# A change to a kernel

A Trainium2 kernel in Tile. Each change is traced through the code before it is run; then its result is given, and at the end why.

## The inputs

From the reference program:

~~~python
kernel_name = 'mk_flamingo_gated_d1_seqx_r2_d109e3'
~~~

The reference program's inputs, by name, type and shape:

~~~text
x: float32 [8, 512, 2048]
ctx_4096: float32 [8, 512, 2048]
mask_Bx1x4096_ff1: float32 [8, 1, 2048]
g_xattn: float32 [1]
g_ffn: float32 [1]
L0_xattn_Wq: float32 [256, 512]
L0_xattn_bq: float32 [256]
L0_xattn_Wk: float32 [256, 512]
L0_xattn_bk: float32 [256]
L0_xattn_Wv: float32 [256, 512]
L0_xattn_bv: float32 [256]
L0_xattn_Wo: float32 [512, 256]
L0_xattn_bo: float32 [512]
L0_ffn_W_res: float32 [16, 2048]
L0_ffn_W_pre: float32 [4, 2048]
L0_ffn_W_post: float32 [4, 2048]
L0_ffn_H_res_base: float32 [4, 4]
L0_ffn_H_pre_base: float32 [4]
L0_ffn_H_post_base: float32 [4]
L0_ffn_gate: float32 [1]
L0_ffn_W_branch: float32 [512, 512]
~~~

## The kernel

This version passes the check below.

~~~python
import math
from contextlib import ExitStack
import concourse.bass as bass
import concourse.tile as tile
from concourse import mybir
from concourse.masks import make_identity
from concourse._compat import with_exitstack
F32 = mybir.dt.float32
F32R = mybir.dt.float32r
F16 = mybir.dt.float16
BF16 = mybir.dt.bfloat16
AF = mybir.ActivationFunctionType
ALU = mybir.AluOpType
AX = mybir.AxisListType
PSUM = bass.MemoryType.PSUM
DRAM = bass.MemoryType.DRAM
P = 128
D = 512
S = 2048
DK = 256
NH = 8
DH = 32
BLK = 512
NBLK = S // BLK
NP = BLK // P
SB = 256
NSB = BLK // SB
PSB = SB // P
NS = 3
NM = 24
EPS_LN = 1e-5
EPS_RMS = 1.1920929e-07
ITERS = 50
TAU = 0.1
QK_CAP = 4096.0
V_CAP = 32768.0
M_UNIT = 16384.0
NEG = 32768.0
W_CAP = 4096.0
@with_exitstack
def gated_xattn_mhc_kernel(
    ctx: ExitStack,
    tc: tile.TileContext,
    x: bass.AP,
    xT: bass.AP,
    cx: bass.AP,
    mask: bass.AP,
    g_x: bass.AP,
    g_f: bass.AP,
    wqkT: bass.AP,
    bqk: bass.AP,
    wvT: bass.AP,
    bv: bass.AP,
    woT: bass.AP,
    bo: bass.AP,
    wmT: bass.AP,
    base: bass.AP,
    gate: bass.AP,
    wb: bass.AP,
    out: bass.AP,
):
    nc = tc.nc
    V, A, G, T, SY = nc.vector, nc.scalar, nc.gpsimd, nc.tensor, nc.sync
    B = x.shape[0]
    NTOT = B * NBLK
    const = ctx.enter_context(tc.tile_pool(name="const", bufs=1))
    dram = ctx.enter_context(tc.tile_pool(name="dram", bufs=1, space=DRAM))
    def ctile(shape, dt, name):
        return const.tile(shape, dt, tag=name, name=name)
    ident = ctile([P, P], F32, "ident")
    make_identity(nc, ident)
    sel = ctile([P, 32], F32, "sel")
    for g in range(4):
        V.tensor_copy(sel[32 * g : 32 * g + 32, :], ident[32 * g : 32 * g + 32, 32 * g : 32 * g + 32])
    eps_ln = ctile([P, 1], F32, "eps_ln")
    V.memset(eps_ln, EPS_LN)
    eps_rms = ctile([P, 1], F32, "eps_rms")
    V.memset(eps_rms, EPS_RMS)
    onesb = ctile([P, P], F32, "onesb")
    V.memset(onesb, 1.0)
    WqkH = ctile([P, 4, 512], F16, "WqkH")
    WqkL = ctile([P, 4, 512], F16, "WqkL")
    WvH = ctile([P, 4, DK], F32R, "WvH")
    WvL = ctile([P, 4, DK], F32R, "WvL")
    WoH = ctile([P, 2, 512], F32R, "WoH")
    WoL = ctile([P, 2, 512], F32R, "WoL")
    WbH = ctile([P, 4, 512], F16, "WbH")
    WbL = ctile([P, 4, 512], F16, "WbL")
    Wm = ctile([P, 16, 32], F32, "Wm")
    wsum = ctile([P, NM], F32, "wsum")
    bqs = ctile([P, 4], F32, "bqs")
    bvr = ctile([2, DK], F32R, "bvr")
    ones2 = ctile([2, P], F32R, "ones2")
    bor = ctile([3, 512], F32R, "bor")
    cs3 = ctile([3, 2], F32, "cs3")
    base_t = ctile([P, NM], F32, "base_t")
    maskT = ctile([P, B * 16], F32, "maskT")
    esc = ctile([P, B * 16], F32, "esc")
    ebi = ctile([P, B * 16], F32, "ebi")
    kap = ctile([P, 1], F32, "kap")
    vl1 = ctile([P, 2], F32, "vl1")
    tgf = ctile([P, 1], F32, "tgf")
    sg = ctile([P, 2], F32, "sg")
    ibw = ctile([P, 1], F32, "ibw")
    eye4 = ctile([P, 16], F32, "eye4")
    mrow_d = dram.tile([3, B * S], F32, tag="mrow_d", name="mrow_d")
    mneg_d = dram.tile([1, B * S], F16, tag="mneg_d", name="mneg_d")
    brow_d = dram.tile([5, 512], F32, tag="brow_d", name="brow_d")
    QS = [ctile([99, NH, SB], F16, f"QS{i}") for i in range(NS)]
    KS = [ctile([99, NH, SB], F16, f"KS{i}") for i in range(NS)]
    with tc.tile_pool(name="set", bufs=1) as st, tc.tile_pool(name="setp", bufs=1, space=PSUM) as sp:
        def stile(shape, dt, name):
            return st.tile(shape, dt, tag=name, name=name)
        for val, rows in ((NEG, [t[96:97] for t in QS]), (-M_UNIT, [r for t in KS for r in (t[97:98], t[98:99])])):
            crow = stile([1, NH, SB], F16, f"crow{int(val)}")
            V.memset(crow, val)
            for r in rows:
                SY.dma_start(r, crow)
        gx = stile([P, 1], F32, "gx")
        SY.dma_start(gx, g_x.partition_broadcast(P))
        gf = stile([P, 1], F32, "gf")
        SY.dma_start(gf, g_f.partition_broadcast(P))
        gt = stile([P, 1], F32, "gt")
        SY.dma_start(gt, gate.partition_broadcast(P))
        tgx = stile([P, 1], F32, "tgx")
        A.activation(tgx, gx, AF.Tanh)
        A.activation(tgf, gf, AF.Tanh)
        A.activation(sg[:, 0:1], gt, AF.Sigmoid)
        A.activation(sg[:, 1:2], gt, AF.Sigmoid, scale=-1.0)
        V.memset(eye4, 0.0)
        for i in range(4):
            V.tensor_copy(eye4[:, 5 * i : 5 * i + 1], onesb[:, 0:1])
        wq = stile([P, 4, 512], F32, "wq")
        SY.dma_start(wq, wqkT.rearrange("(c p) e -> p c e", p=P))
        bb = stile([P, 512], F32, "bb")
        SY.dma_start(bb, bqk.partition_broadcast(P))
        wab = stile([P, 4, 512], F32, "wab")
        V.scalar_tensor_tensor(wab, wq, -1.0, wq, ALU.mult, ALU.max)
        l1 = sp.tile([P, 512], F32, tag="l1", name="l1")
        for c in range(4):
            T.matmul(l1, onesb, wab[:, c, :], start=(c == 0), stop=(c == 3))
        bab = stile([P, 512], F32, "bab")
        V.scalar_tensor_tensor(bab, bb, -1.0, bb, ALU.mult, ALU.max)
        bnd = stile([P, 512], F32, "bnd")
        V.scalar_tensor_tensor(bnd, l1, math.sqrt(S), bab, ALU.mult, ALU.add)
        bmx = stile([P, 2], F32, "bmx")
        V.tensor_reduce(bmx, bnd.rearrange("p (t e) -> p t e", t=2), AX.X, ALU.max)
        V.tensor_scalar(bmx, bmx, 1e-18, 1.0 / QK_CAP, ALU.max, ALU.mult)
        al = stile([P, 2], F32, "al")
        V.reciprocal(al, bmx)
        V.tensor_tensor(kap, bmx[:, 0:1], bmx[:, 1:2], ALU.mult)
        V.tensor_scalar(kap, kap, 1.0 / math.sqrt(DH), None, ALU.mult)
        for c in range(4):
            for t in range(2):
                sl = slice(256 * t, 256 * t + 256)
                V.tensor_scalar(wq[:, c, sl], wq[:, c, sl], al[:, t : t + 1], None, ALU.mult)
        A.copy(WqkH, wq)
        V.tensor_tensor(WqkL, wq, WqkH, ALU.subtract)
        bcol = stile([P, 4], F32, "bcol")
        SY.dma_start(bcol, bqk.rearrange("(m p) -> p m", p=P))
        for t in range(2):
            V.tensor_scalar(bqs[:, 2 * t : 2 * t + 2], bcol[:, 2 * t : 2 * t + 2], al[:, t : t + 1], None, ALU.mult)
        wv = stile([P, 4, DK], F32, "wv")
        SY.dma_start(wv, wvT.rearrange("(c p) e -> p c e", p=P))
        A.copy(WvH, wv)
        V.tensor_tensor(WvL, wv, WvH.bitcast(F32), ALU.subtract)
        V.scalar_tensor_tensor(wab[:, :, :DK], wv, -1.0, wv, ALU.mult, ALU.max)
        lv = sp.tile([P, DK], F32, tag="lv", name="lv")
        for c in range(4):
            T.matmul(lv, onesb, wab[:, c, :DK], start=(c == 0), stop=(c == 3))
        V.tensor_reduce(vl1[:, 0:1], lv, AX.X, ALU.max)
        bvb = stile([P, DK], F32, "bvb")
        SY.dma_start(bvb, bv.partition_broadcast(P))
        V.tensor_reduce(vl1[:, 1:2], bvb, AX.X, ALU.max, apply_absolute_value=True)
        V.tensor_scalar(vl1, vl1, 1.0 / V_CAP, 1e-18, ALU.mult, ALU.add)
        bv1 = stile([1, DK], F32, "bv1")
        SY.dma_start(bv1, bv.rearrange("(o e) -> o e", o=1))
        bvh = stile([1, 2, 512], F32R, "bvh")
        V.tensor_copy(bvh[:, 0, :DK], bv1)
        V.tensor_tensor(bvh[:, 1, :DK], bv1, bvh[:, 0, :DK].bitcast(F32), ALU.subtract)
        for t in range(2):
            SY.dma_start(brow_d[t : t + 1, :DK], bvh[:, t, :DK].bitcast(F32))
        SY.dma_start(bvr.bitcast(F32), brow_d[0:2, :DK])
        V.tensor_copy(ones2, onesb[0:2, :])
        wo = stile([P, 2, 512], F32, "wo")
        SY.dma_start(wo, woT.rearrange("(c p) d -> p c d", p=P))
        V.tensor_scalar(wo, wo, tgx, None, ALU.mult)
        A.copy(WoH, wo)
        V.tensor_tensor(WoL, wo, WoH.bitcast(F32), ALU.subtract)
        bo32 = stile([1, 512], F32, "bo32")
        SY.dma_start(bo32, bo.rearrange("(o e) -> o e", o=1))
        V.tensor_scalar(bo32, bo32, tgx[0:1, :], None, ALU.mult)
        boh = stile([1, 2, 512], F32R, "boh")
        V.tensor_copy(boh[:, 0, :], bo32)
        V.tensor_tensor(boh[:, 1, :], bo32, boh[:, 0, :].bitcast(F32), ALU.subtract)
        for t, r in ((0, 2), (1, 3), (0, 4)):
            SY.dma_start(brow_d[r : r + 1, :], boh[:, t, :].bitcast(F32))
        SY.dma_start(bor.bitcast(F32), brow_d[2:5, :])
        wbr = stile([P, 4, 512], F32, "wbr")
        SY.dma_start(wbr, wb.rearrange("(c p) e -> p c e", p=P))
        wmx = stile([P, 1], F32, "wmx")
        V.tensor_reduce(wmx, wbr.rearrange("p c e -> p (c e)"), AX.X, ALU.max, apply_absolute_value=True)
        wms = sp.tile([P, 1], F32, tag="wms", name="wms")
        T.matmul(wms, onesb, wmx, start=True, stop=True)
        V.tensor_scalar(ibw, wms, 1e-18, 1.0 / W_CAP, ALU.max, ALU.mult)
        sbw = stile([P, 1], F32, "sbw")
        V.reciprocal(sbw, ibw)
        V.tensor_scalar(wbr, wbr, sbw, None, ALU.mult)
        A.copy(WbH, wbr)
        V.tensor_tensor(WbL, wbr, WbH, ALU.subtract)
        V.memset(Wm, 0.0)
        V.memset(Wm[:, :, NM : NM + 1], 1.0)
        SY.dma_start(Wm[:, :, 0:NM], wmT.rearrange("(c p) m -> p c m", p=P))
        ws = sp.tile([P, 32], F32, tag="ws", name="ws")
        for k in range(16):
            T.matmul(ws, onesb, Wm[:, k, :], start=(k == 0), stop=(k == 15))
        A.copy(wsum, ws[:, :NM])
        SY.dma_start(base_t, base.partition_broadcast(P))
        V.memset(cs3[:, 0:1], 1.0)
        V.tensor_copy(cs3[:, 1:2], ident[0:3, 2:3])
        V.tensor_tensor(cs3[:, 0:1], cs3[:, 0:1], cs3[:, 1:2], ALU.subtract)
        mk = stile([B, S], F32, "mk")
        SY.dma_start(mk, mask)
        mh = stile([B, 2, S], F32R, "mh")
        V.tensor_copy(mh[:, 0, :], mk)
        V.tensor_tensor(mh[:, 1, :], mk, mh[:, 0, :].bitcast(F32), ALU.subtract)
        for r, t in ((0, 0), (1, 0), (2, 1)):
            SY.dma_start(mrow_d[r : r + 1, :].rearrange("o (b s) -> (o b) s", b=B), mh[:, t, :].bitcast(F32))
        on = stile([B, S], F32, "on")
        V.tensor_scalar(on, mk, 0.0, None, ALU.is_gt)
        ng = stile([B, S], F16, "ng")
        V.tensor_scalar(ng, on, 1.0, NEG, ALU.subtract, ALU.mult)
        SY.dma_start(mneg_d.rearrange("o (b s) -> (o b) s", b=B), ng)
        mkt = stile([B * 16, P], F32, "mkt")
        SY.dma_start(mkt, mask.rearrange("b (k w) -> (b k) w", w=P))
        mT = sp.tile([P, B * 16], F32, tag="mT", name="mT")
        T.transpose(mT, mkt, ident[: B * 16, : B * 16])
        V.tensor_copy(maskT, mT)
        onT = stile([P, B * 16], F32, "onT")
        V.tensor_scalar(onT, maskT, 0.0, None, ALU.is_gt)
        anp = sp.tile([P, B * 16], F32, tag="anp", name="anp")
        T.matmul(anp, onesb, onT, start=True, stop=True)
        any_ = stile([P, B * 16], F32, "any_")
        V.tensor_scalar(any_, anp, 0.0, None, ALU.is_gt)
        V.tensor_scalar(esc, onT, kap, None, ALU.mult)
        V.tensor_tensor(ebi, onT, any_, ALU.subtract)
        V.tensor_scalar(ebi, ebi, 1e9, None, ALU.mult)
    xp_ = ctx.enter_context(tc.tile_pool(name="xp", bufs=4))
    lnp = ctx.enter_context(tc.tile_pool(name="lnp", bufs=3))
    xsp = ctx.enter_context(tc.tile_pool(name="xsp", bufs=2))
    xnp = ctx.enter_context(tc.tile_pool(name="xnp", bufs=2))
    xhp = ctx.enter_context(tc.tile_pool(name="xhp", bufs=5))
    evp = ctx.enter_context(tc.tile_pool(name="evp", bufs=2))
    ctp = ctx.enter_context(tc.tile_pool(name="ctp", bufs=3))
    cth = ctx.enter_context(tc.tile_pool(name="cth", bufs=2))
    xtp = ctx.enter_context(tc.tile_pool(name="xtp", bufs=2))
    ep = ctx.enter_context(tc.tile_pool(name="ep", bufs=2))
    op_ = ctx.enter_context(tc.tile_pool(name="op", bufs=2))
    gp = ctx.enter_context(tc.tile_pool(name="gp", bufs=1))
    mp = ctx.enter_context(tc.tile_pool(name="mp", bufs=2))
    fp = ctx.enter_context(tc.tile_pool(name="fp", bufs=2))
    f1 = ctx.enter_context(tc.tile_pool(name="f1", bufs=1))
    skp = ctx.enter_context(tc.tile_pool(name="skp", bufs=1))
    qdp = ctx.enter_context(tc.tile_pool(name="qdp", bufs=3, space=DRAM))
    x1d = ctx.enter_context(tc.tile_pool(name="x1d", bufs=4, space=DRAM))
    ps_s = ctx.enter_context(tc.tile_pool(name="ps_s", bufs=2, space=PSUM))
    ps_p = ctx.enter_context(tc.tile_pool(name="ps_p", bufs=2, space=PSUM))
    ps_f = ctx.enter_context(tc.tile_pool(name="ps_f", bufs=1, space=PSUM))
    ps_t = ctx.enter_context(tc.tile_pool(name="ps_t", bufs=1, space=PSUM))
    NV = 4
    VH = [ctile([P, NH, 33], F16, f"VH{i}") for i in range(NV)]
    VL = [ctile([P, NH, 32], F16, f"VL{i}") for i in range(NV)]
    for t in VH:
        V.memset(t[:, :, 32:33], 1.0)
    sinv = [ctile([P, 2], F32, f"sinv{i}") for i in range(NV)]
    EXP_SET = "natural_log_exp_and_others"
    A.preload_act_table_set(EXP_SET)
    xtile = {}
    rawx = {}
    nmean = {}
    rstd1 = {}
    nb1 = {}
    sq2 = {}
    x1s = {}
    G4 = {}
    ob = {}
    def rsqrt(pool, v, eps, n, name):
        r = pool.tile([P, n], F32, tag=f"{name}_r", name=f"{name}_r")
        A.activation(r, v, AF.Ln, bias=eps)
        A.activation(r, r, AF.Exp, scale=-0.5)
        t = pool.tile([P, n], F32, tag=f"{name}_t", name=f"{name}_t")
        V.tensor_tensor(t, r, r, ALU.mult)
        u = pool.tile([P, n], F32, tag=f"{name}_u", name=f"{name}_u")
        V.scalar_tensor_tensor(u, v, eps, t, ALU.add, ALU.mult)
        V.tensor_scalar(u, u, -0.5, 1.5, ALU.mult, ALU.add)
        V.tensor_tensor(r, r, u, ALU.mult)
        return r
    def load_x(n):
        b, k = divmod(n, NBLK)
        t = xp_.tile([P, 4, BLK], F32, tag="xt", name="xt")
        SY.dma_start(t, x[b, :, k * BLK : (k + 1) * BLK].rearrange("(c p) s -> p c s", p=P))
        xtile[n] = t
    def stats(b):
        lg = ps_t.tile([P, 512], F32, tag="t", name="lgx")
        for k in range(16):
            xt_ = xtp.tile([P, 512], F32, tag="xTt", name="xTt")
            SY.dma_start(xt_, xT[b, k * P : (k + 1) * P, :])
            g = k % 4
            T.matmul(lg[32 * g : 32 * g + 32, :], Wm[:, k, :], xt_, start=(k < 4), stop=(k >= 12))
        lgs = xsp.tile([P, 512], F32, tag="xs", name="lgs")
        A.copy(lgs, lg)
        rp = ps_t.tile([P, 4, 32], F32, tag="t", name="rawp")
        for c in range(4):
            T.matmul(rp[:, c, :], lgs[:, c * P : (c + 1) * P], sel, start=True, stop=True)
        rw = lnp.tile([P, 4, 32], F32, tag="rawx", name="rawx")
        V.tensor_copy(rw, rp)
        rawx[b] = rw
        nm = lnp.tile([P, 4], F32, tag="nmean", name="nmean")
        V.tensor_scalar(nm, rw[:, :, NM], -1.0 / S, None, ALU.mult)
        nmean[b] = nm
        yield
        sq = lnp.tile([P, 4, 2], F32, tag="sq1", name="sq1")
        for c in range(4):
            for k in range(2):
                xs = xsp.tile([P, 1024], F32, tag="xs", name="xs")
                SY.dma_start(xs, x[b, c * P : (c + 1) * P, k * 1024 : (k + 1) * 1024])
                A.activation(xs, xs, AF.Square, bias=nm[:, c : c + 1], accum_out=sq[:, c, k : k + 1])
            if c == 1:
                yield
        var = lnp.tile([P, 4], F32, tag="var1", name="var1")
        V.tensor_tensor(var, sq[:, :, 0], sq[:, :, 1], ALU.add)
        V.tensor_scalar(var, var, 1.0 / S, None, ALU.mult)
        r = rsqrt(lnp, var, eps_ln, 4, "ln1")
        nb = lnp.tile([P, 4], F32, tag="nb1", name="nb1")
        V.tensor_tensor(nb, nm, r, ALU.mult)
        rstd1[b], nb1[b] = r, nb
        yield
    qds = {}
    def proj(n):
        b, k = divmod(n, NBLK)
        xt = xtile[n]
        hs, ls = [], []
        for c in range(4):
            xn = xnp.tile([P, BLK], F32, tag="xn", name="xn")
            G.tensor_scalar(xn, xt[:, c, :], rstd1[b][:, c : c + 1], nb1[b][:, c : c + 1], ALU.mult, ALU.add)
            h = xhp.tile([P, BLK], F16, tag="xh", name="xh")
            A.copy(h, xn)
            l = xhp.tile([P, BLK], F16, tag="xl", name="xl")
            G.tensor_tensor(l, xn, h, ALU.subtract)
            hs.append(h)
            ls.append(l)
        qd = qdp.tile([2, 4, 2, P, BLK], F16, tag="qd", name="qd")
        qds[n] = qd
        for m in range(4):
            ps = ps_p.tile([P, BLK], F32, tag="p", name="qk")
            ms = slice(m * P, (m + 1) * P)
            for c in range(4):
                T.matmul(ps, WqkH[:, c, ms], hs[c], start=(c == 0), stop=False)
                T.matmul(ps, WqkH[:, c, ms], ls[c], start=False, stop=False)
                T.matmul(ps, WqkL[:, c, ms], hs[c], start=False, stop=(c == 3))
            ev = evp.tile([P, 2, BLK], F16, tag="ev", name="ev")
            A.activation(ev[:, 0, :], ps, AF.Identity, bias=bqs[:, m : m + 1])
            V.scalar_tensor_tensor(ev[:, 1, :], ps, bqs[:, m : m + 1], ev[:, 0, :], ALU.add, ALU.subtract)
            SY.dma_start(qd[m // 2, 0:2, m % 2].rearrange("t p s -> p t s"), ev)
            yield
    def stack(m):
        n, j = divmod(m, NSB)
        i = m % NS
        qd = qds[n]
        for dst, side, parts in ((QS[i], 0, (0, 1, 0)), (KS[i], 1, (0, 0, 1))):
            for r, t in enumerate(parts):
                SY.dma_start(
                    dst[32 * r : 32 * r + 32, :, :],
                    qd[side, t, :, :, j * SB : (j + 1) * SB].rearrange("m (h r) s -> r (m h) s", r=DH),
                )
        off = n * BLK + j * SB
        SY.dma_start(KS[i][96:97, :, :], mneg_d[:, off : off + SB].unsqueeze(1).broadcast_to([1, NH, SB]))
    def vproj(t):
        b, p = divmod(t, 16)
        ct = ctp.tile([P, 4, P], F32, tag="ct", name="ct")
        SY.dma_start(ct, cx[b, :, p * P : (p + 1) * P].rearrange("(c p) s -> p c s", p=P))
        ch = cth.tile([P, 4, P], F32R, tag="ch", name="ch")
        am = cth.tile([P, 1], F32, tag="am", name="am")
        V.tensor_reduce(am, ct.rearrange("p c s -> p (c s)"), AX.X, ALU.max, apply_absolute_value=True)
        A.copy(ch, ct)
        cl = cth.tile([P, 4, P], F32R, tag="cl", name="cl")
        G.tensor_tensor(cl, ct, ch.bitcast(F32), ALU.subtract)
        ps = ps_p.tile([P, BLK], F32, tag="p", name="vp")
        amp = ps[:, DK : DK + 1]
        T.matmul(amp, onesb, am, start=True, stop=True)
        si = sinv[t % NV]
        V.tensor_scalar(si[:, 0:1], amp, vl1[:, 0:1], vl1[:, 1:2], ALU.mult, ALU.add)
        V.reciprocal(si[:, 1:2], si[:, 0:1])
        for c in range(4):
            T.matmul(ps[:, :DK], ch[:, c, :], WvH[:, c, :], start=(c == 0), stop=False)
            T.matmul(ps[:, :DK], ch[:, c, :], WvL[:, c, :], start=False, stop=False)
            T.matmul(ps[:, :DK], cl[:, c, :], WvH[:, c, :], start=False, stop=False)
        T.matmul(ps[:, :DK], ones2, bvr, start=False, stop=True)
        vv = ps[:, :DK].rearrange("p (h d) -> p h d", d=DH)
        vh = VH[t % NV][:, :, 0:32]
        A.activation(vh, vv, AF.Copy, scale=si[:, 1:2])
        V.scalar_tensor_tensor(VL[t % NV], vv, si[:, 1:2], vh, ALU.mult, ALU.subtract)
    mxs = {}
    def smax(t):
        m, p = divmod(t, PSB)
        q, kk = QS[m % NS], KS[m % NS]
        if p == 0:
            mxs[m] = mp.tile([P, NH, PSB], F32, tag="mx", name="mx")
        mx = mxs[m]
        sl = slice(p * P, (p + 1) * P)
        sc = ps_s.tile([P, NH, P], F32, tag="s", name="smax")
        for h in range(NH):
            T.matmul(sc[:, h, :], q[0:97, h, sl], kk[0:97, h, sl], start=True, stop=True)
        V.tensor_reduce(mx[:, :, p], sc, AX.X, ALU.max)
        if p < PSB - 1:
            return
        V.tensor_scalar(mx, mx, -NEG * M_UNIT, 1.0 / M_UNIT, ALU.max, ALU.mult)
        mt = sc[0 : NH * PSB, 0, :]
        T.transpose(mt, mx.rearrange("p h n -> p (h n)"), ident)
        mh = mp.tile([NH * PSB, 2, P], F16, tag="mh", name="mh")
        A.copy(mh[:, 0, :], mt)
        V.tensor_tensor(mh[:, 1, :], mt, mh[:, 0, :], ALU.subtract)
        for r in range(2):
            SY.dma_start(q[97 + r : 98 + r, :, :].rearrange("o h s -> o (h s)"), mh[:, r, :])
    es = {}
    def expo(t):
        m, p = divmod(t, PSB)
        q, kk = QS[m % NS], KS[m % NS]
        sl = slice(p * P, (p + 1) * P)
        sc = ps_s.tile([P, NH, P], F32, tag="s", name="sT")
        for h in range(NH):
            T.matmul(sc[:, h, :], kk[0:99, h, sl], q[0:99, h, sl], start=True, stop=True)
        e32 = ep.tile([P, NH, P], F32, tag="e32", name="e32")
        A.activation(e32, sc, AF.Exp, bias=ebi[:, t : t + 1], scale=esc[:, t : t + 1])
        eh = ep.tile([P, NH, P], F16, tag="eh", name="eh")
        A.activation(eh, sc, AF.Exp, bias=ebi[:, t : t + 1], scale=esc[:, t : t + 1])
        el = e32.rearrange("p h s -> p (h s)").bitcast(F16)[:, 0 : NH * P].rearrange("p (h s) -> p h s", h=NH)
        V.tensor_tensor(el, e32, eh, ALU.subtract)
        es[t] = (eh, el)
    def attv(t):
        n, p = divmod(t, NP)
        if p == 0:
            ob[n] = op_.tile([P, NP, DK + 1], F32, tag="o", name="o")
        o = ob[n]
        eh, el = es.pop(t)
        u = ps_t.tile([P, NH, 33], F32, tag="t", name="u")
        vh, vl = VH[t % NV], VL[t % NV]
        for h in range(NH):
            T.matmul(u[:, h, :], eh[:, h, :], vh[:, h, :], start=True, stop=False)
            T.matmul(u[:, h, 0:32], eh[:, h, :], vl[:, h, :], start=False, stop=False)
            T.matmul(u[:, h, :], el[:, h, :], vh[:, h, :], start=False, stop=True)
        r = mp.tile([P, NH], F32, tag="rc", name="rc")
        V.reciprocal(r, u[:, :, 32])
        V.scalar_tensor_tensor(
            o[:, p, 0:DK].rearrange("p (h d) -> p h d", d=DH),
            u[:, :, 0:32],
            sinv[t % NV][:, 0:1],
            r.unsqueeze(2).broadcast_to([P, NH, DH]),
            ALU.mult,
            ALU.mult,
        )
    def outp(n):
        b, k = divmod(n, NBLK)
        o = ob.pop(n)
        gi = A.activation(o[:, :, 0:DK], o[:, :, 0:DK], AF.Gelu)
        with tc.issue_after(gi.ins), tc.high_priority():
            A.preload_act_table_set(EXP_SET)
        j0 = n * NP
        for p in range(NP):
            G.tensor_scalar(o[:, p, 0:DK], o[:, p, 0:DK], maskT[:, j0 + p : j0 + p + 1], None, ALU.mult)
        G.tensor_copy(o[:, :, DK], maskT[:, j0 : j0 + NP])
        g4 = ps_t.tile([P, DK + 1], F32, tag="t", name="g4")
        for p in range(NP):
            T.matmul(g4[32 * p : 32 * p + 32, :], Wm[:, k * NP + p, :], o[:, p, :], start=True, stop=True)
        if k == 0:
            g4s = lnp.tile([P, DK + 1], F32, tag="g4s", name="g4s")
            V.tensor_copy(g4s, g4)
            G4[b] = g4s
        else:
            V.tensor_tensor(G4[b], g4, G4[b], ALU.add)
        mr = gp.tile([3, BLK], F32R, tag="mr", name="mr")
        SY.dma_start(mr.bitcast(F32), mrow_d[:, n * BLK : (n + 1) * BLK])
        ghs, gls = [], []
        for e in range(2):
            gt_ = ps_t.tile([P, BLK], F32, tag="t", name="gT")
            for p in range(NP):
                T.transpose(gt_[:, p * P : (p + 1) * P], o[:, p, e * P : (e + 1) * P], ident)
            gh = gp.tile([P, BLK], F32R, tag=f"gh{e}", name="gh")
            A.copy(gh, gt_)
            gl = gp.tile([P, BLK], F32R, tag=f"gl{e}", name="gl")
            V.tensor_tensor(gl, gt_, gh.bitcast(F32), ALU.subtract)
            ghs.append(gh)
            gls.append(gl)
        if k == 0:
            sq2[b] = lnp.tile([P, 4, NBLK], F32, tag="sq2", name="sq2")
            x1s[b] = x1d.tile([D, S], F32, tag="x1s", name="x1s")
        xt = xtile.pop(n)
        yield
        for c in range(4):
            ps = ps_p.tile([P, BLK], F32, tag="p", name="op")
            cs = slice(c * P, (c + 1) * P)
            for e in range(2):
                T.matmul(ps, WoH[:, e, cs], ghs[e], start=(e == 0), stop=False)
                T.matmul(ps, WoH[:, e, cs], gls[e], start=False, stop=False)
                T.matmul(ps, WoL[:, e, cs], ghs[e], start=False, stop=False)
            T.matmul(ps, bor[:, cs], mr, start=False, stop=True)
            V.tensor_tensor(xt[:, c, :], ps, xt[:, c, :], ALU.add)
            jk = f1.tile([P, BLK], BF16, tag="junk", name="junk2")
            A.activation(jk, xt[:, c, :], AF.Square, bias=nmean[b][:, c : c + 1], accum_out=sq2[b][:, c, k : k + 1])
            if c < 3:
                yield
        SY.dma_start(x1s[b][:, k * BLK : (k + 1) * BLK].rearrange("(c p) s -> p c s", p=P), xt)
    def ffn(bs):
        nb_ = len(bs)
        NT = 4 * nb_
        tg = ""
        raw = f1.tile([P, NT, 32], F32, tag="raw" + tg, name="raw")
        sqv = f1.tile([P, NT], F32, tag="sqv" + tg, name="sqv")
        m1 = f1.tile([P, NT], F32, tag="m1" + tg, name="m1")
        for bi, b in enumerate(bs):
            gtp = ps_f.tile([P, 3, 32], F32, tag="t", name="gtp")
            for e in range(2):
                T.matmul(gtp[:, e, :], G4[b][:, e * P : (e + 1) * P], sel, start=True, stop=True)
            T.matmul(gtp[0:3, 2, :], G4[b][:, DK : DK + 1].broadcast_to([P, 3]), sel, start=True, stop=True)
            gth = f1.tile([P, 2, 32], F32R, tag="gth", name="gth")
            V.tensor_copy(gth, gtp[:, 0:2, :])
            gtl = f1.tile([P, 2, 32], F32R, tag="gtl", name="gtl")
            V.tensor_tensor(gtl, gtp[:, 0:2, :], gth.bitcast(F32), ALU.subtract)
            ch3 = f1.tile([3, 32], F32R, tag="ch3", name="ch3")
            V.tensor_copy(ch3, gtp[0:3, 2, :])
            cl3 = f1.tile([3, 32], F32, tag="cl3", name="cl3")
            V.tensor_tensor(cl3, gtp[0:3, 2, :], ch3.bitcast(F32), ALU.subtract)
            V.tensor_scalar(cl3, cl3, cs3[:, 1:2], None, ALU.mult)
            c3 = f1.tile([3, 32], F32R, tag="c3", name="c3")
            V.scalar_tensor_tensor(c3, ch3.bitcast(F32), cs3[:, 0:1], cl3, ALU.mult, ALU.add)
            la = ps_f.tile([32, 512], F32, tag="t", name="la")
            for e in range(2):
                T.matmul(la, gth[:, e, :], WoH[:, e, :], start=(e == 0), stop=False)
                T.matmul(la, gth[:, e, :], WoL[:, e, :], start=False, stop=False)
                T.matmul(la, gtl[:, e, :], WoH[:, e, :], start=False, stop=False)
            T.matmul(la, c3, bor, start=False, stop=True)
            las = fp.tile([P, 512], F32, tag="xpre", name="las", bufs=1)[0:32, :]
            A.copy(las, la)
            lt = ps_f.tile([P, 4, 32], F32, tag="t", name="lt")
            for c in range(4):
                T.transpose(lt[:, c, :], las[:, c * P : (c + 1) * P], ident[:32, :32])
            V.tensor_tensor(raw[:, 4 * bi : 4 * bi + 4, :], lt, rawx[b], ALU.add)
            V.tensor_reduce(sqv[:, 4 * bi : 4 * bi + 4], sq2[b], AX.X, ALU.add)
            V.tensor_copy(m1[:, 4 * bi : 4 * bi + 4], nmean[b])
            yield
        def tl(n, name, shape=None):
            return skp.tile(shape or [P, NT, n], F32, tag=name + tg, name=name)
        mean = tl(1, "mean", [P, NT])
        V.tensor_scalar(mean, raw[:, :, NM], 1.0 / S, None, ALU.mult)
        dm = tl(1, "dm", [P, NT])
        V.tensor_tensor(dm, mean, m1, ALU.add)
        V.tensor_tensor(dm, dm, dm, ALU.mult)
        var = tl(1, "var", [P, NT])
        V.scalar_tensor_tensor(var, sqv, 1.0 / S, dm, ALU.mult, ALU.subtract)
        V.tensor_scalar(var, var, 0.0, None, ALU.max)
        rstd = rsqrt(skp, var, eps_ln, NT, "ln2" + tg)
        ms = tl(1, "ms", [P, NT])
        V.tensor_tensor(ms, rstd, rstd, ALU.mult)
        V.tensor_tensor(ms, ms, var, ALU.mult)
        rrms = rsqrt(skp, ms, eps_rms, NT, "rms" + tg)
        sc_ = tl(1, "sc_", [P, NT])
        V.tensor_tensor(sc_, rrms, rstd, ALU.mult)
        def bc(t, n):
            return t.unsqueeze(2).broadcast_to([P, NT, n])
        lg = tl(NM, "lg")
        V.tensor_tensor(lg, bc(mean, NM), wsum.unsqueeze(1).broadcast_to([P, NT, NM]), ALU.mult)
        V.tensor_tensor(lg, raw[:, :, 0:NM], lg, ALU.subtract)
        V.tensor_tensor(lg, lg, bc(sc_, NM), ALU.mult)
        V.tensor_tensor(lg, lg, base_t.unsqueeze(1).broadcast_to([P, NT, NM]), ALU.add)
        pp = lg[:, :, 16:24].rearrange("p n (w j) -> p n w j", j=4)
        mx = tl(2, "mx2")
        mxb = mx.unsqueeze(3).broadcast_to([P, NT, 2, 4])
        V.tensor_reduce(mx, pp, AX.X, ALU.max)
        hp = tl(8, "hp")
        hp4 = hp.rearrange("p n (w j) -> p n w j", j=4)
        b4 = lambda t: t.unsqueeze(2).broadcast_to([P, t.shape[1], 4])
        V.tensor_tensor(hp4, pp, mxb, ALU.subtract)
        A.activation(hp, hp, AF.Exp)
        V.tensor_reduce(mx, hp4, AX.X, ALU.add)
        V.reciprocal(mx, mx)
        V.tensor_tensor(hp4, hp4, mxb, ALU.mult)
        L = tl(16, "L")
        V.tensor_scalar(L, lg[:, :, 0:16], 1.0 / TAU, None, ALU.mult)
        E = tl(16, "E")
        sm = tl(4, "sm")
        rows = L.rearrange("p n (i j) -> p (n i) j", j=4)
        erow = E.rearrange("p n (i j) -> p (n i) j", j=4)
        smf = sm.rearrange("p n i -> p (n i)")
        L4 = L.rearrange("p n (i j) -> p n i j", j=4)
        E4 = E.rearrange("p n (i j) -> p n i j", j=4)
        colb = sm.unsqueeze(2).broadcast_to([P, NT, 4, 4])
        for it in range(ITERS):
            for ax in range(2):
                if it == 0:
                    if True:
                        V.tensor_reduce(sm if ax else smf, rows if ax == 0 else L4.rearrange("p n i j -> p n j i"), AX.X, ALU.max)
                    if ax == 0:
                        V.tensor_tensor(rows, rows, b4(smf), ALU.subtract)
                    else:
                        V.tensor_tensor(L4, L4, colb, ALU.subtract)
                A.activation(E, L, AF.Exp)
                if ax == 0:
                    V.tensor_reduce(smf, erow, AX.X, ALU.add)
                else:
                    V.tensor_reduce(sm, E4.rearrange("p n i j -> p n j i"), AX.X, ALU.add)
                A.activation(sm, sm, AF.Ln)
                if ax == 0:
                    V.tensor_tensor(rows, rows, b4(smf), ALU.subtract)
                else:
                    V.tensor_tensor(L4, L4, colb, ALU.subtract)
                yield
        A.activation(E, L, AF.Exp)
        V.tensor_scalar(E, E, sg[:, 0:1], None, ALU.mult)
        V.scalar_tensor_tensor(E, eye4.unsqueeze(1).broadcast_to([P, NT, 16]), sg[:, 1:2], E, ALU.mult, ALU.add)
        rt = tl(1, "rt", [P, NT])
        V.tensor_scalar(rt, rstd, tgf, None, ALU.mult)
        V.tensor_reduce(smf, erow, AX.X, ALU.add)
        V.tensor_tensor(sm, sm, bc(rt, 4), ALU.mult)
        nmn = tl(1, "nmn", [P, NT])
        V.tensor_scalar(nmn, mean, -1.0, None, ALU.mult)
        V.tensor_tensor(sm, sm, bc(nmn, 4), ALU.mult)
        V.tensor_tensor(E, E, bc(rt, 16), ALU.mult)
        V.tensor_tensor(E, E, eye4.unsqueeze(1).broadcast_to([P, NT, 16]), ALU.add)
        pre = tl(4, "pre")
        V.tensor_tensor(pre, hp[:, :, 0:4], bc(rstd, 4), ALU.mult)
        prc = tl(1, "prc", [P, NT])
        V.tensor_reduce(prc, pre, AX.X, ALU.add)
        V.tensor_tensor(prc, prc, nmn, ALU.mult)
        post = tl(4, "post")
        V.tensor_scalar(post, hp[:, :, 4:8], tgf, ibw, ALU.mult, ALU.mult)
        yield
        for bi, b in enumerate(bs):
            yield from mix(b, bi, (E, sm, pre, prc, post))
    def mix(b, bi, maps):
        E, cst, pre, prc, post = maps
        for c in range(4):
            n = 4 * bi + c
            x1 = []
            for j in range(4):
                t = fp.tile([P, 512], F32, tag="x1", name="x1", bufs=5)
                SY.dma_start(t, x1s[b][c * P : (c + 1) * P, 512 * j : 512 * j + 512])
                x1.append(t)
            xp = fp.tile([P, 512], F32, tag="xpre", name="xpre", bufs=1)
            A.activation(xp, x1[0], AF.Identity, scale=pre[:, n, 0:1], bias=prc[:, n : n + 1])
            for j in range(1, 4):
                V.scalar_tensor_tensor(xp, x1[j], pre[:, n, j : j + 1], xp, ALU.mult, ALU.add)
            pt = ps_f.tile([P, 4, P], F32, tag="t", name="xpT")
            for e in range(4):
                T.transpose(pt[:, e, :], xp[:, e * P : (e + 1) * P], ident)
            ph = fp.tile([P, 4, P], F16, tag="ph", name="ph", bufs=1)
            A.copy(ph, pt)
            pl = fp.tile([P, 4, P], F16, tag="pl", name="pl", bufs=1)
            V.tensor_tensor(pl, pt, ph, ALU.subtract)
            yield
            y = ps_f.tile([P, 512], F32, tag="t", name="y")
            for e in range(4):
                T.matmul(y, ph[:, e, :], WbH[:, e, :], start=(e == 0), stop=False)
                T.matmul(y, ph[:, e, :], WbL[:, e, :], start=False, stop=False)
                T.matmul(y, pl[:, e, :], WbH[:, e, :], start=False, stop=(e == 3))
            for i in range(4):
                w = fp.tile([P, 512], F32, tag="w", name="w")
                A.activation(w, x1[0], AF.Identity, scale=E[:, n, 4 * i : 4 * i + 1], bias=cst[:, n, i : i + 1])
                for j in range(1, 4):
                    V.scalar_tensor_tensor(w, x1[j], E[:, n, 4 * i + j : 4 * i + j + 1], w, ALU.mult, ALU.add)
                V.scalar_tensor_tensor(w, y, post[:, n, i : i + 1], w, ALU.mult, ALU.add)
                SY.dma_start(out[b, c * P : (c + 1) * P, 512 * i : 512 * i + 512], w)
                yield
    GROUPS = [tuple(range(i, min(i + 2, B))) for i in range(0, B - 2, 2)] + [(b,) for b in range(max(B - 2, 0), B)]
    LAST = {g[-1]: g for g in GROUPS}
    NT_ = NTOT * NP
    work = []
    def run(gen, steps=None):
        for _ in gen:
            pass
    run(stats(0))
    for n in range(min(2, NTOT)):
        load_x(n)
    run(proj(0))
    stack(0)
    vproj(0)
    stack(1)
    vproj(1)
    smax(0)
    smax(1)
    fillers = []
    ffns = []
    total = {}
    for t in range(NT_ + NP):
        n, p = divmod(t, NP)
        b, k = divmod(n, NBLK)
        if t < NT_:
            if p == 0:
                if n + 2 < NTOT:
                    load_x(n + 2)
                if n + 1 < NTOT:
                    pj = proj(n + 1)
                if k == 1 and b + 1 < B:
                    sgen = stats(b + 1)
            if n + 1 < NTOT:
                next(pj, None)
            expo(t)
        if t >= 1 and t - 1 < NT_:
            attv(t - 1)
        if p == 0 and 1 <= n <= NTOT:
            og = outp(n - 1)
            oi = n - 1
        if t + 2 < NT_:
            vproj(t + 2)
            if p == 1 and n + 1 < NTOT:
                run(pj)
                stack(NSB * (n + 1))
            if p == 3:
                stack(NSB * (n + 1) + 1)
            smax(t + 2)
        if b + 1 < B and k in (1, 2):
            next(sgen, None)
        if n >= 1:
            next(og, None)
            if p == 3:
                run(og)
                bb_ = oi // NBLK
                if oi % NBLK == NBLK - 1 and bb_ in LAST:
                    ffns.append(ffn(LAST[bb_]))
        for _ in range(5):
            while ffns and next(ffns[0], 0) == 0:
                ffns.pop(0)
    for f in ffns:
        run(f)
def _layout(inputs):
    import numpy as np
    a = {k: np.asarray(v) for k, v in inputs.items()}
    c = np.ascontiguousarray
    f = "L0_ffn_"
    t = "L0_xattn_"
    return {
        "x": c(a["x"]),
        "xT": c(a["x"].transpose(0, 2, 1)),
        "cx": c(a["ctx_4096"]),
        "mask": c(a["mask_Bx1x4096_ff1"].reshape(a["x"].shape[0], -1)),
        "g_x": c(a["g_xattn"]),
        "g_f": c(a["g_ffn"]),
        "wqkT": c(np.concatenate([a[t + "Wq"], a[t + "Wk"]], 0).T),
        "bqk": c(np.concatenate([a[t + "bq"], a[t + "bk"]], 0)),
        "wvT": c(a[t + "Wv"].T),
        "bv": c(a[t + "bv"]),
        "woT": c(a[t + "Wo"].T),
        "bo": c(a[t + "bo"]),
        "wmT": c(np.concatenate([a[f + "W_res"], a[f + "W_pre"], a[f + "W_post"]], 0).T),
        "base": c(np.concatenate([a[f + "H_res_base"].reshape(-1), a[f + "H_pre_base"], a[f + "H_post_base"]], 0)),
        "gate": c(a[f + "gate"]),
        "wb": c(a[f + "W_branch"]),
    }
def kernel(**inputs):
    import numpy as _np
    import concourse.bacc as _bacc
    import concourse.tile as _tile
    from concourse import mybir as _mybir
    from concourse.bass_utils import run_bass_kernel_spmd as _run
    nc = _bacc.Bacc("TRN2", target_bir_lowering=False, num_devices=1)
    arrays, args = {}, []
    for name, a in _layout(inputs).items():
        arrays[f"in_{name}_dram"] = a
        args.append(nc.dram_tensor(f"in_{name}_dram", a.shape, _mybir.dt.from_np(a.dtype), kind="ExternalInput").ap())
    shape = tuple(_np.asarray(inputs["x"]).shape)
    args.append(nc.dram_tensor("out_0_dram", shape, _mybir.dt.from_np(_np.dtype("float32")), kind="ExternalOutput").ap())
    with _tile.TileContext(nc) as tc:
        gated_xattn_mhc_kernel(tc, *args)
    r = _run(nc, [arrays], core_ids=[0])
    return r.results[0]["out_0_dram"]
~~~

## The check

Each version is built for the chip and then run in the instruction-level simulator with its race detector on. The run must end, and the outputs must be finite and agree with the reference within bounds. A version can fail by a data race, a semaphore race, a deadlock, NaN or inf, wrong values, a read of memory that it has not written, or a refusal by the build. The simulator fills memory that was never written with NaN and refuses most reads of bytes that still belong to an earlier tile. Tile gives a tile its slot at its first write; tiles of one tag take their slots in the order in which the code first writes them, while other ready work may be reordered; a deadlock over slots is found when the kernel is built.

## Change 1, to the kernel above

~~~diff
--- before.py
+++ after.py
@@ -245,15 +245,15 @@
         V.tensor_scalar(esc, onT, kap, None, ALU.mult)
         V.tensor_tensor(ebi, onT, any_, ALU.subtract)
         V.tensor_scalar(ebi, ebi, 1e9, None, ALU.mult)
-    xp_ = ctx.enter_context(tc.tile_pool(name="xp", bufs=4))
+    xp_ = ctx.enter_context(tc.tile_pool(name="xp", bufs=16))
     lnp = ctx.enter_context(tc.tile_pool(name="lnp", bufs=3))
     xsp = ctx.enter_context(tc.tile_pool(name="xsp", bufs=2))
     xnp = ctx.enter_context(tc.tile_pool(name="xnp", bufs=2))
     xhp = ctx.enter_context(tc.tile_pool(name="xhp", bufs=5))
     evp = ctx.enter_context(tc.tile_pool(name="evp", bufs=2))
-    ctp = ctx.enter_context(tc.tile_pool(name="ctp", bufs=3))
+    ctp = ctx.enter_context(tc.tile_pool(name="ctp", bufs=2))
     cth = ctx.enter_context(tc.tile_pool(name="cth", bufs=2))
-    xtp = ctx.enter_context(tc.tile_pool(name="xtp", bufs=2))
+    xtp = ctx.enter_context(tc.tile_pool(name="xtp", bufs=4))
     ep = ctx.enter_context(tc.tile_pool(name="ep", bufs=2))
     op_ = ctx.enter_context(tc.tile_pool(name="op", bufs=2))
     gp = ctx.enter_context(tc.tile_pool(name="gp", bufs=1))
@@ -297,18 +297,29 @@
         return r
     def load_x(n):
         b, k = divmod(n, NBLK)
-        t = xp_.tile([P, 4, BLK], F32, tag="xt", name="xt")
-        SY.dma_start(t, x[b, :, k * BLK : (k + 1) * BLK].rearrange("(c p) s -> p c s", p=P))
-        xtile[n] = t
+        xtile[n] = []
+        for c in range(4):
+            t = xp_.tile([P, BLK], F32, tag="xt", name="xt")
+            SY.dma_start(t, x[b, c * P : (c + 1) * P, k * BLK : (k + 1) * BLK])
+            xtile[n].append(t)
     def stats(b):
-        lg = ps_t.tile([P, 512], F32, tag="t", name="lgx")
-        for k in range(16):
-            xt_ = xtp.tile([P, 512], F32, tag="xTt", name="xTt")
-            SY.dma_start(xt_, xT[b, k * P : (k + 1) * P, :])
-            g = k % 4
-            T.matmul(lg[32 * g : 32 * g + 32, :], Wm[:, k, :], xt_, start=(k < 4), stop=(k >= 12))
-        lgs = xsp.tile([P, 512], F32, tag="xs", name="lgs")
-        A.copy(lgs, lg)
+        lgs = xsp.tile([P, 512], F32, tag="lgs", name="lgs", bufs=1)
+        for q4 in range(4):
+            xts = []
+            for g in range(4):
+                xt_ = xtp.tile([P, 512], F32, tag="xTt", name="xTt")
+                k = 4 * q4 + g
+                SY.dma_start(xt_, xT[b, k * P : (k + 1) * P, :])
+                xts.append(xt_)
+            yield
+            lg = ps_t.tile([P, 512], F32, tag="t", name="lgx")
+            for g in range(4):
+                T.matmul(lg[32 * g : 32 * g + 32, :], Wm[:, 4 * q4 + g, :], xts[g], start=True, stop=True)
+            if q4 == 0:
+                V.tensor_copy(lgs, lg)
+            else:
+                V.tensor_tensor(lgs, lg, lgs, ALU.add)
+            yield
         rp = ps_t.tile([P, 4, 32], F32, tag="t", name="rawp")
         for c in range(4):
             T.matmul(rp[:, c, :], lgs[:, c * P : (c + 1) * P], sel, start=True, stop=True)
@@ -322,11 +333,10 @@
         sq = lnp.tile([P, 4, 2], F32, tag="sq1", name="sq1")
         for c in range(4):
             for k in range(2):
-                xs = xsp.tile([P, 1024], F32, tag="xs", name="xs")
+                xs = xsp.tile([P, 1024], F32, tag="xs", name="xs", bufs=1)
                 SY.dma_start(xs, x[b, c * P : (c + 1) * P, k * 1024 : (k + 1) * 1024])
                 A.activation(xs, xs, AF.Square, bias=nm[:, c : c + 1], accum_out=sq[:, c, k : k + 1])
-            if c == 1:
-                yield
+            yield
         var = lnp.tile([P, 4], F32, tag="var1", name="var1")
         V.tensor_tensor(var, sq[:, :, 0], sq[:, :, 1], ALU.add)
         V.tensor_scalar(var, var, 1.0 / S, None, ALU.mult)
@@ -342,7 +352,7 @@
         hs, ls = [], []
         for c in range(4):
             xn = xnp.tile([P, BLK], F32, tag="xn", name="xn")
-            G.tensor_scalar(xn, xt[:, c, :], rstd1[b][:, c : c + 1], nb1[b][:, c : c + 1], ALU.mult, ALU.add)
+            G.tensor_scalar(xn, xt[c], rstd1[b][:, c : c + 1], nb1[b][:, c : c + 1], ALU.mult, ALU.add)
             h = xhp.tile([P, BLK], F16, tag="xh", name="xh")
             A.copy(h, xn)
             l = xhp.tile([P, BLK], F16, tag="xl", name="xl")
@@ -400,28 +410,23 @@
         vh = VH[t % NV][:, :, 0:32]
         A.activation(vh, vv, AF.Copy, scale=si[:, 1:2])
         V.scalar_tensor_tensor(VL[t % NV], vv, si[:, 1:2], vh, ALU.mult, ALU.subtract)
-    mxs = {}
     def smax(t):
         m, p = divmod(t, PSB)
         q, kk = QS[m % NS], KS[m % NS]
-        if p == 0:
-            mxs[m] = mp.tile([P, NH, PSB], F32, tag="mx", name="mx")
-        mx = mxs[m]
         sl = slice(p * P, (p + 1) * P)
         sc = ps_s.tile([P, NH, P], F32, tag="s", name="smax")
         for h in range(NH):
             T.matmul(sc[:, h, :], q[0:97, h, sl], kk[0:97, h, sl], start=True, stop=True)
-        V.tensor_reduce(mx[:, :, p], sc, AX.X, ALU.max)
-        if p < PSB - 1:
-            return
+        mx = mp.tile([P, NH], F32, tag="mx", name="mx")
+        V.tensor_reduce(mx, sc, AX.X, ALU.max)
         V.tensor_scalar(mx, mx, -NEG * M_UNIT, 1.0 / M_UNIT, ALU.max, ALU.mult)
-        mt = sc[0 : NH * PSB, 0, :]
-        T.transpose(mt, mx.rearrange("p h n -> p (h n)"), ident)
-        mh = mp.tile([NH * PSB, 2, P], F16, tag="mh", name="mh")
+        mt = sc[0:NH, 0, :]
+        T.transpose(mt, mx, ident)
+        mh = mp.tile([NH, 2, P], F16, tag="mh", name="mh")
         A.copy(mh[:, 0, :], mt)
         V.tensor_tensor(mh[:, 1, :], mt, mh[:, 0, :], ALU.subtract)
         for r in range(2):
-            SY.dma_start(q[97 + r : 98 + r, :, :].rearrange("o h s -> o (h s)"), mh[:, r, :])
+            SY.dma_start(q[97 + r : 98 + r, :, sl], mh[:, r, :])
     es = {}
     def expo(t):
         m, p = divmod(t, PSB)
@@ -473,7 +478,7 @@
         for p in range(NP):
             T.matmul(g4[32 * p : 32 * p + 32, :], Wm[:, k * NP + p, :], o[:, p, :], start=True, stop=True)
         if k == 0:
-            g4s = lnp.tile([P, DK + 1], F32, tag="g4s", name="g4s")
+            g4s = lnp.tile([P, DK + 1], F32, tag="g4s", name="g4s", bufs=2)
             V.tensor_copy(g4s, g4)
             G4[b] = g4s
         else:
@@ -504,50 +509,53 @@
                 T.matmul(ps, WoH[:, e, cs], gls[e], start=False, stop=False)
                 T.matmul(ps, WoL[:, e, cs], ghs[e], start=False, stop=False)
             T.matmul(ps, bor[:, cs], mr, start=False, stop=True)
-            V.tensor_tensor(xt[:, c, :], ps, xt[:, c, :], ALU.add)
+            V.tensor_tensor(xt[c], ps, xt[c], ALU.add)
             jk = f1.tile([P, BLK], BF16, tag="junk", name="junk2")
-            A.activation(jk, xt[:, c, :], AF.Square, bias=nmean[b][:, c : c + 1], accum_out=sq2[b][:, c, k : k + 1])
-            if c < 3:
-                yield
-        SY.dma_start(x1s[b][:, k * BLK : (k + 1) * BLK].rearrange("(c p) s -> p c s", p=P), xt)
+            A.activation(jk, xt[c], AF.Square, bias=nmean[b][:, c : c + 1], accum_out=sq2[b][:, c, k : k + 1])
+            SY.dma_start(x1s[b][cs, k * BLK : (k + 1) * BLK], xt[c])
+            yield
+    raws = {}
+    def rawmap(b):
+        gtp = ps_t.tile([P, 3, 32], F32, tag="t", name="gtp")
+        for e in range(2):
+            T.matmul(gtp[:, e, :], G4[b][:, e * P : (e + 1) * P], sel, start=True, stop=True)
+        T.matmul(gtp[0:3, 2, :], G4[b][:, DK : DK + 1].broadcast_to([P, 3]), sel, start=True, stop=True)
+        gth = f1.tile([P, 2, 32], F32R, tag="gth", name="gth")
+        V.tensor_copy(gth, gtp[:, 0:2, :])
+        gtl = f1.tile([P, 2, 32], F32R, tag="gtl", name="gtl")
+        V.tensor_tensor(gtl, gtp[:, 0:2, :], gth.bitcast(F32), ALU.subtract)
+        ch3 = f1.tile([3, 32], F32R, tag="ch3", name="ch3")
+        V.tensor_copy(ch3, gtp[0:3, 2, :])
+        cl3 = f1.tile([3, 32], F32, tag="cl3", name="cl3")
+        V.tensor_tensor(cl3, gtp[0:3, 2, :], ch3.bitcast(F32), ALU.subtract)
+        V.tensor_scalar(cl3, cl3, cs3[:, 1:2], None, ALU.mult)
+        c3 = f1.tile([3, 32], F32R, tag="c3", name="c3")
+        V.scalar_tensor_tensor(c3, ch3.bitcast(F32), cs3[:, 0:1], cl3, ALU.mult, ALU.add)
+        la = ps_t.tile([32, 512], F32, tag="t", name="la")
+        for e in range(2):
+            T.matmul(la, gth[:, e, :], WoH[:, e, :], start=(e == 0), stop=False)
+            T.matmul(la, gth[:, e, :], WoL[:, e, :], start=False, stop=False)
+            T.matmul(la, gtl[:, e, :], WoH[:, e, :], start=False, stop=False)
+        T.matmul(la, c3, bor, start=False, stop=True)
+        las = xsp.tile([P, 512], F32, tag="lgs", name="las", bufs=1)[0:32, :]
+        A.copy(las, la)
+        lt = ps_t.tile([P, 4, 32], F32, tag="t", name="lt")
+        for c in range(4):
+            T.transpose(lt[:, c, :], las[:, c * P : (c + 1) * P], ident[:32, :32])
+        rw = lnp.tile([P, 4, 34], F32, tag="raw", name="raw")
+        V.tensor_tensor(rw[:, :, 0:32], lt, rawx[b], ALU.add)
+        V.tensor_reduce(rw[:, :, 32], sq2[b], AX.X, ALU.add)
+        V.tensor_copy(rw[:, :, 33], nmean[b])
+        raws[b] = rw
     def ffn(bs):
         nb_ = len(bs)
         NT = 4 * nb_
         tg = ""
-        raw = f1.tile([P, NT, 32], F32, tag="raw" + tg, name="raw")
-        sqv = f1.tile([P, NT], F32, tag="sqv" + tg, name="sqv")
-        m1 = f1.tile([P, NT], F32, tag="m1" + tg, name="m1")
+        raw = f1.tile([P, NT, 34], F32, tag="raw" + tg, name="raw")
         for bi, b in enumerate(bs):
-            gtp = ps_f.tile([P, 3, 32], F32, tag="t", name="gtp")
-            for e in range(2):
-                T.matmul(gtp[:, e, :], G4[b][:, e * P : (e + 1) * P], sel, start=True, stop=True)
-            T.matmul(gtp[0:3, 2, :], G4[b][:, DK : DK + 1].broadcast_to([P, 3]), sel, start=True, stop=True)
-            gth = f1.tile([P, 2, 32], F32R, tag="gth", name="gth")
-            V.tensor_copy(gth, gtp[:, 0:2, :])
-            gtl = f1.tile([P, 2, 32], F32R, tag="gtl", name="gtl")
-            V.tensor_tensor(gtl, gtp[:, 0:2, :], gth.bitcast(F32), ALU.subtract)
-            ch3 = f1.tile([3, 32], F32R, tag="ch3", name="ch3")
-            V.tensor_copy(ch3, gtp[0:3, 2, :])
-            cl3 = f1.tile([3, 32], F32, tag="cl3", name="cl3")
-            V.tensor_tensor(cl3, gtp[0:3, 2, :], ch3.bitcast(F32), ALU.subtract)
-            V.tensor_scalar(cl3, cl3, cs3[:, 1:2], None, ALU.mult)
-            c3 = f1.tile([3, 32], F32R, tag="c3", name="c3")
-            V.scalar_tensor_tensor(c3, ch3.bitcast(F32), cs3[:, 0:1], cl3, ALU.mult, ALU.add)
-            la = ps_f.tile([32, 512], F32, tag="t", name="la")
-            for e in range(2):
-                T.matmul(la, gth[:, e, :], WoH[:, e, :], start=(e == 0), stop=False)
-                T.matmul(la, gth[:, e, :], WoL[:, e, :], start=False, stop=False)
-                T.matmul(la, gtl[:, e, :], WoH[:, e, :], start=False, stop=False)
-            T.matmul(la, c3, bor, start=False, stop=True)
-            las = fp.tile([P, 512], F32, tag="xpre", name="las", bufs=1)[0:32, :]
-            A.copy(las, la)
-            lt = ps_f.tile([P, 4, 32], F32, tag="t", name="lt")
-            for c in range(4):
-                T.transpose(lt[:, c, :], las[:, c * P : (c + 1) * P], ident[:32, :32])
-            V.tensor_tensor(raw[:, 4 * bi : 4 * bi + 4, :], lt, rawx[b], ALU.add)
-            V.tensor_reduce(sqv[:, 4 * bi : 4 * bi + 4], sq2[b], AX.X, ALU.add)
-            V.tensor_copy(m1[:, 4 * bi : 4 * bi + 4], nmean[b])
-            yield
+            V.tensor_copy(raw[:, 4 * bi : 4 * bi + 4, :], raws[b])
+        sqv, m1 = raw[:, :, 32], raw[:, :, 33]
+        yield
         def tl(n, name, shape=None):
             return skp.tile(shape or [P, NT, n], F32, tag=name + tg, name=name)
         mean = tl(1, "mean", [P, NT])
@@ -677,54 +685,58 @@
     def run(gen, steps=None):
         for _ in gen:
             pass
+    load_x(0)
     run(stats(0))
-    for n in range(min(2, NTOT)):
-        load_x(n)
     run(proj(0))
+    load_x(1)
     stack(0)
-    vproj(0)
+    for t in range(2):
+        vproj(t)
+        smax(t)
+    pj = proj(1)
+    for _ in range(3):
+        next(pj)
     stack(1)
-    vproj(1)
-    smax(0)
-    smax(1)
-    fillers = []
     ffns = []
-    total = {}
+    og = sgen = None
     for t in range(NT_ + NP):
         n, p = divmod(t, NP)
         b, k = divmod(n, NBLK)
         if t < NT_:
-            if p == 0:
-                if n + 2 < NTOT:
-                    load_x(n + 2)
-                if n + 1 < NTOT:
-                    pj = proj(n + 1)
-                if k == 1 and b + 1 < B:
-                    sgen = stats(b + 1)
-            if n + 1 < NTOT:
-                next(pj, None)
+            if p == 2 and n + 2 < NTOT:
+                load_x(n + 2)
             expo(t)
-        if t >= 1 and t - 1 < NT_:
+        if 1 <= t <= NT_:
             attv(t - 1)
-        if p == 0 and 1 <= n <= NTOT:
-            og = outp(n - 1)
-            oi = n - 1
-        if t + 2 < NT_:
-            vproj(t + 2)
-            if p == 1 and n + 1 < NTOT:
+        if t < NT_:
+            if p == 0 and n + 1 < NTOT:
                 run(pj)
                 stack(NSB * (n + 1))
-            if p == 3:
+            if p == 2 and n + 1 < NTOT:
                 stack(NSB * (n + 1) + 1)
-            smax(t + 2)
-        if b + 1 < B and k in (1, 2):
-            next(sgen, None)
-        if n >= 1:
+            if p == 3 and n + 2 < NTOT:
+                pj = proj(n + 2)
+            if t + 2 < NT_:
+                smax(t + 2)
+                vproj(t + 2)
+            if k == 0 and p == 0 and b + 1 < B:
+                sgen = stats(b + 1)
+            if p != 0:
+                next(pj, None)
+            if sgen:
+                next(sgen, None)
+                next(sgen, None)
+        if p == 0 and 1 <= n:
+            og = outp(n - 1)
+            next(og)
+        if og:
             next(og, None)
-            if p == 3:
-                run(og)
-                bb_ = oi // NBLK
-                if oi % NBLK == NBLK - 1 and bb_ in LAST:
+        if n >= 1 and p == 3:
+            run(og)
+            bb_, kk_ = divmod(n - 1, NBLK)
+            if kk_ == NBLK - 1:
+                rawmap(bb_)
+                if bb_ in LAST:
                     ffns.append(ffn(LAST[bb_]))
         for _ in range(5):
             while ffns and next(ffns[0], 0) == 0:
~~~

### Trace

1. Inventory of the diff.
- Pools: `xp` 4→16 buffers (each tile now `[P, BLK]`), `ctp` 3→2, `xtp` 2→4.
- `load_x`: four tiles per block in tag `xt`, one DMA each.
- `stats`: `lgs` moves to tag `lgs` of `xsp` with `bufs=1`; four partial sums through `ps_t` tag `t`; a yield after each load group and each sum.
- `stats`, second part: `xs` gets `bufs=1`, with a yield for every c.
- `proj`: reads `xt[c]`.
- `smax`: per tile, `mx` `[P, NH]`, `mh` `[NH, 2, P]`, writes only `sl` of rows 97 and 98.
- `outp`: `g4s` `bufs=2`; stores per c; always yields.
- `rawmap(b)`: new, in `ps_t`; `las` in `xsp` tag `lgs`, `bufs=1`; `raw` of 34 columns in `lnp`.
- `ffn`: copies `raws[b]`; `sqv` and `m1` become views.
- Driver: new order of `stack`, `smax`, `vproj`, `proj`, `stats`, `outp`, `rawmap`.

2. Space. `xp` holds 16 × 2 KiB = 32 KiB, as 4 × 8 KiB did. `xsp` goes from 8 KiB to 2 + 4 = 6 KiB, `ctp` loses 2 KiB, `xtp` gains 4 KiB, `g4s` loses about 1 KiB, and the new `raw` in `lnp` adds 3 × 544 bytes. Net growth is under 1 KiB. The total depends on B, and no sum is formed.

3. Can `load_x(n + 2)` block on slots? At n, p=2, the 16 slots cover blocks n-1 to n+2. The new four tiles take the slots of block n-2, whose last uses are in `outp(n-2)`, closed by `run(og)` at p=3 of block n-1. All those accessors are earlier in the code.

4. Are the stacks written before use? Before the loop, `stack(0)` precedes `smax(0)` and `smax(1)`, and three steps of `proj(1)` precede `stack(1)`. Is `stack(1)` waiting on `proj(1)`? It has n=0, j=1, so `qds[0]` suffices.
- t=0: `run(pj)`, `stack(2)` to slot 2, then `smax(2)` with m=1.
- t=2: `stack(3)` to slot 0, whose last readers are `expo(0)` and `expo(1)`; then `smax(4)` with m=2.
- t=4: `stack(4)` to slot 1, after `expo(3)`.
- t=6: `smax(8)` with m=4.
Each read follows its write.

5. `smax` operands. `mx` `[128, 8]` transposes into `sc[0:NH, 0, :]`, 8 partitions by 128, after the reduce has read `sc`. `mh` has heads on its partitions, and `q[97 + r : 98 + r, :, sl]` walks h then s on one partition, so 8 × 128 elements match in order. `expo(t)` reads only `sl` of rows 97 and 98, and `smax(t)` wrote exactly that `sl`. This place holds.

6. Does `proj` of a new batch find `rstd1`? `stats(1)` starts at t=0 with two `next` calls per t. It yields 8 times in the partial sums, once after `nmean`, and four times in the squares, so call 14 sets `rstd1[1]`. That is t=6. `proj(4)` first runs at t=11 (n=2, p=3).

7. PSUM sums in `stats`. Each of the four matmuls writes its own 32 partitions with `start=True, stop=True`, hence its own quadrant. The Trainium skill's PSUM page says the bits are cleared per bank and written quadrant, so the four do not disturb one another. The add reads one PSUM input and one SBUF input, which VectorE allows. `lg` is written and read within one generator step, so `ps_t` with one slot is not held over a yield here.

8. `lgs`, in contrast, is held over yields: its first write is at q4=0 and its last reader is the `rp` matmul after the q4=3 yield. Does another tile of tag `lgs` get written in between? The only other one is `las` in `rawmap`.
- `rawmap(0)` runs when n-1=3, p=3: t=19.
- At t=16, b=1 and k=0, so `sgen = stats(2)` when `b + 1 < B`, that is when B ≥ 3.
- t=16: call 1 loads, call 2 writes `lgs` by `V.tensor_copy(lgs, lg)`.
- t=17, 18: calls 3 to 6 do q4=1 and q4=2.
- t=19: calls 7 and 8 do q4=3 and stop at the final `yield` of that loop.
- t=19, later in the same trip: `rawmap(0)` issues `A.copy(las, la)`.
- t=20: call 9 issues `T.matmul(rp[:, c, :], lgs[...], sel, ...)`.
The last reader of `lgs` therefore comes after the first write of `las`, in one slot.

9. Can reordering rescue this? `A.copy(las, la)` needs the slot of `lgs`, which is released only after the `rp` matmuls. `rp` is a tile of `ps_t` tag `t` with one slot; its predecessors in code order in that tag include `la` and `lt`. `la` is released only after `A.copy(las, la)` has read it, and `lt` is first written from `las`. So `rp` cannot obtain its slot before `las` exists, and `las` cannot obtain its slot before `rp` has been written. The cycle is closed: `las` → release of `lgs` → `rp` → release of `la` → `las`.

10. Does B reach 3? The code forms groups by `range(0, B - 2, 2)`, which yields pairs only for B ≥ 3, and `ffn(bs)` is written for several batches. With B = 2 there is no `stats(2)`, and `rawmap(0)` at t=19 would find `lgs` of `stats(1)` long released. The pairing code makes B ≥ 3 the likelier reading.

11. Remaining places. `g4s` with two slots: batch b is last read in `rawmap(b)` at p=3 of n=4(b+1), and the third tile is written a batch later. `raws` keeps three tiles, and `ffn` copies them at its first step, soon after its append. `mr`, `gh0` and `gl0` of `outp(n)` finish at `run(og)` before the next `outp`. The four `xtp` tiles of one q4 are all read in the following step before the next four. Nothing else is found.

12. Weighing. The only fault found is the slot cycle between `lgs`, `las`, `la` and `rp`, certain on every schedule when there are at least three batches. Because slots are assigned while the kernel is built, the build is expected to report a deadlock before any simulation. The residual doubt is B.

Verdict before the run: it deadlocks (chance of passing: 8 in 100).

### Result

The version deadlocked.

~~~text
DeadlockException: Deadlock detected!
Tile xs_3700 (needed by I-3701, InstDMACopy from kernel.py::337) is waiting for a slot of tag 'xs' (without tag= or offset=, a tile's tag is its name) of pool 'xsp' (bufs=1); all of that tag's slots are held by xs_3697.
Tile las_3531 (needed by I-3532, InstTensorCopy from kernel.py::541) is waiting for a slot of tag 'lgs' of pool 'xsp' (bufs=1); all of that tag's slots are held by lgs_3051.
Tile e32_3760 (needed by I-3761, InstActivation from kernel.py::439) is waiting for a slot of tag 'e32' (without tag= or offset=, a tile's tag is its name) of pool 'ep' (bufs=2); all of that tag's slots are held by e32_3362, e32_3551.
Tile smax_3920 (needed by I-3921, InstMatmult from kernel.py::419) is waiting for a slot of tag 's' of pool 'ps_s' (bufs=2); all of that tag's slots are held by sT_3751, sT_3871.
Tile mr_4296 (needed by I-4297, InstDMACopy from kernel.py::487) is waiting for a slot of tag 'mr' (without tag= or offset=, a tile's tag is its name) of pool 'gp' (bufs=1); all of that tag's slots are held by mr_3717.
Tile ct_4389 (needed by I-4390, InstDMACopy from kernel.py::391) is waiting for a slot of tag 'ct' (without tag= or offset=, a tile's tag is its name) of pool 'ctp' (bufs=2); all of that tag's slots are held by ct_4057, ct_4256.
Tile xt_4428 (needed by I-4429, InstDMACopy from kernel.py::303) is waiting for a slot of tag 'xt' (without tag= or offset=, a tile's tag is its name) of pool 'xp' (bufs=16); all of that tag's slots are held by xt_2106, xt_2108, xt_2110, xt_2112, xt_2651, xt_2653, xt_2655, xt_2657, xt_3225, xt_3227, xt_3229, xt_3231, xt_3863, xt_3865, xt_3867, xt_3869.
Tile ch_4059 (needed by I-4062, InstTensorCopy from kernel.py::395) is waiting for a slot of tag 'ch' (without tag= or offset=, a tile's tag is its name) of pool 'cth' (bufs=2); all of that tag's slots are held by ch_3814, ch_3940.
[cut]
~~~

## Trying a fix

Steps 8 and 9 found this: `las_3531` waits for the single slot of tag `lgs` in `xsp`, held by `lgs_3051`. The repair here gives them separate slots; tag `xpre` of `fp` already exists and is released inside each step of `mix`, so `las` fits there.

~~~diff
--- before.py
+++ after.py
@@ -538,5 +538,5 @@
             T.matmul(la, gtl[:, e, :], WoH[:, e, :], start=False, stop=False)
         T.matmul(la, c3, bor, start=False, stop=True)
-        las = xsp.tile([P, 512], F32, tag="lgs", name="las", bufs=1)[0:32, :]
+        las = fp.tile([P, 512], F32, tag="xpre", name="las", bufs=1)[0:32, :]
         A.copy(las, la)
         lt = ps_t.tile([P, 4, 32], F32, tag="t", name="lt")
~~~

`las` then waits only for an earlier `xp`, whose last readers are the `xpT` transposes before any yield. `la` and `lt` can finish, and `rp` gets its slot and releases `lgs`. No memory is added, since `xpre` already holds one `[P, 512]` F32 tile. The other printed waits look like consequences, but the message is cut. The risk left is a numerical fault or race that the deadlock hid, chiefly in the per-tile `smax` stores. Chance of passing: 88 in 100.

The patched version passed the check.

The run confirms the repair as a whole: the deadlock is gone and the outputs agree, in the simulator and not on a chip. The patch cures the fault and gives up sharing `lgs` storage. The forecast's "waits only for an earlier `xp`" is too narrow: `xpre` can also be held by an earlier batch's `las`, whose last readers are the `lt` transposes. A separate `las` tag would also serve, for 2 KiB per partition; its fit is untested.

## Why change 1 failed

The rule is the stated one: tiles of one tag are first written in code order, so in a one-slot tag a later tile must never be needed by the last reader of the earlier one.

Before the change, three things protected these lines: `las` used tag `xpre` of `fp`, `la` and `lt` were in `ps_f`, and `lgs` had no `yield` before the `rp` matmuls.

On a chip. The build stops while the instructions are being ordered, so no program exists and nothing reaches a chip.

The trace in hindsight. The verdict was right. Step 8 decided it with the recounted calls, and step 9 closed the cycle through the single `ps_t` slot, a link that comes from the code and that the visible message does not print. Step 10 left B open, calling "B ≥ 3 the likelier reading". The result supports it: at a `rawmap` trip an unfinished `stats` can hold `lgs` only if a batch two later exists. Step 11's "soon after its append" does not hold for every group: `ffns` is served from its head, five calls a trip. The group `(B - 2,)` is appended 16 trips, or 80 calls, after a pair whose `ffn` takes 142, so its copy of `raws` waits until that pair is done. The three `raw` slots still suffice, since only one more batch follows. Step 12 names no second fault, and the pass of the patched version showed none.

To carry over. When a generator gains yields while it holds a tile of a one-slot tag, list every first write of that tag that other code can issue before the tile's last reader. Then check whether that reader waits on the newcomer, through its data or through a slot that it needs, here in PSUM.
